# A change to a kernel

A Trainium2 kernel in Tile for eight cores. Each change is traced through the code before it is run; then its result is given, and at the end why.

## The inputs

From the reference program:

~~~python
kernel_name = 'mk_adj_resnorm_d1_adj_r2_eda5fe'
~~~

The reference program's inputs, by name, type and shape, before any split over the cores:

~~~text
x: bfloat16 [64, 128, 512]
adj: bfloat16 [64, 128, 128]
L0_gnn_n2e_q_w: bfloat16 [512, 512]
L0_gnn_n2e_q_b: bfloat16 [512]
L0_gnn_n2e_k_w: bfloat16 [512, 512]
L0_gnn_n2e_k_b: bfloat16 [512]
L0_gnn_n2e_v_w: bfloat16 [512, 512]
L0_gnn_n2e_v_b: bfloat16 [512]
L0_gnn_e2n_q_w: bfloat16 [512, 512]
L0_gnn_e2n_q_b: bfloat16 [512]
L0_gnn_e2n_k_w: bfloat16 [512, 512]
L0_gnn_e2n_k_b: bfloat16 [512]
L0_gnn_e2n_v_w: bfloat16 [512, 512]
L0_gnn_e2n_v_b: bfloat16 [512]
L0_gnn_norm1_g: bfloat16 [512]
L0_gnn_norm1_b: bfloat16 [512]
L0_gnn_norm2_g: bfloat16 [512]
L0_gnn_norm2_b: bfloat16 [512]
L0_gnn_norm3_g: bfloat16 [512]
L0_gnn_norm3_b: bfloat16 [512]
L0_gnn_ffn_w1: bfloat16 [2048, 512]
L0_gnn_ffn_b1: bfloat16 [2048]
L0_gnn_ffn_w2: bfloat16 [512, 2048]
L0_gnn_ffn_b2: bfloat16 [512]
~~~

## The kernel

This version passes the check below.

~~~python
from concourse import mybir
import concourse.bass as bass
import concourse.replica_groups as rg
from concourse.libnrt import PhysicalAddress
from concourse.masks import make_identity
BF = mybir.dt.bfloat16
F32 = mybir.dt.float32
ACT = mybir.ActivationFunctionType
OP = mybir.AluOpType
AX = mybir.AxisListType
ADD_MIN = None
NG = 8
P = 128
D = 512
H = 8
EPS = 1e-5
NEG = -1e30
T0 = 4
def input_shard_spec():
    ax = ("core_a", "core_b", "hbm")
    pre = "L0_gnn_"
    spec = {"x": (ax, None, None), "adj": (ax, None, None)}
    for nme in ("e2n_q_w", "e2n_k_w", "e2n_v_w"):
        spec[pre + nme] = (ax[:2], ax[2])
    spec[pre + "ffn_w1"] = (ax, None)
    spec[pre + "ffn_w2"] = (None, ax)
    spec[pre + "ffn_b1"] = (ax,)
    return spec
def kernel(tc, ins, outs):
    nc = tc.nc
    out = outs[0][:]
    W = {k[len("L0_gnn_"):]: v[:] for k, v in ins.items() if k.startswith("L0_gnn_")}
    x, adj = ins["x"][:], ins["adj"][:]
    import contextlib
    es = contextlib.ExitStack()
    with es:
        const = es.enter_context(tc.sbuf_pool(name="const", bufs=1))
        wp = es.enter_context(tc.sbuf_pool(name="wp", bufs=1))
        stg = es.enter_context(tc.sbuf_pool(name="stg", bufs=1))
        act = es.enter_context(tc.sbuf_pool(name="act", bufs=2))
        att = es.enter_context(tc.sbuf_pool(name="att", bufs=2))
        sml = es.enter_context(tc.sbuf_pool(name="sml", bufs=4))
        ps_s = es.enter_context(tc.psum_pool(name="ps_s", bufs=4))
        ps_t = es.enter_context(tc.psum_pool(name="ps_t", bufs=2))
        ps_m = es.enter_context(tc.psum_pool(name="ps_m", bufs=2))
        dram = es.enter_context(tc.tile_pool(name="dram", bufs=1, space=bass.MemoryType.DRAM))
        idb = const.tile([P, P], BF, name="idb")
        make_identity(nc, idb[:])
        warm = const.tile([P, 1], F32, name="warm")
        nc.vector.memset(warm[:], 0.0)
        wz = const.tile([P, D], BF, name="wz")
        nc.vector.memset(wz[:], 0.0)
        epst = const.tile([P, 1], F32, name="epst")
        nc.vector.memset(epst[:], EPS)
        mhalf = const.tile([P, 1], F32, name="mhalf")
        nc.gpsimd.memset(mhalf[:], -0.5)
        xn = const.tile([P, NG, D], BF, name="xn")
        xr = x.rearrange("g p f -> p g f")
        stage = act.tile([P, 16, D], BF, name="stage", tag="hT", bufs=1)
        def wsrc(name):
            return W[name].rearrange("(c p) i -> p c i", p=P)
        rowsA = ["n2e_q_b", "n2e_k_b"]
        rowsB = ["e2n_q_b", "e2n_k_b", "norm1_g", "norm1_b", "norm2_g", "norm2_b", "ffn_b1"]
        NA, NR = 8, 4 * 6 + 2 + 8
        NB = NR - NA
        vrowA = const.tile([NA, P], BF, name="vrowA")
        vrowB = att.tile([P, 4, P], BF, name="vrowB", tag="bb", bufs=1)[0:NB, 0, :]
        col = {}
        def load_rows(names, t, r0, base, eng):
            for nme in names:
                n = W[nme].shape[0] // P
                eng.dma_start(out=t[r0 - base:r0 - base + n, :], in_=W[nme].rearrange("(c p) -> c p", p=P))
                col[nme] = r0
                r0 += n
        bc = {}
        def load_bc(nme, eng):
            t = const.tile([P, D], BF, name="bc_" + nme)
            eng.dma_start(out=t[:], in_=W[nme].unsqueeze(0).to_broadcast([P, D]))
            bc[nme] = t
        xT = [const.tile([P, 4, D], BF, name=f"xT{h}") for h in range(2)]
        wT = {}
        for nme in ["n2e_q_w", "n2e_k_w", "n2e_v_w"]:
            wT[nme] = wp.tile([P, 4, D], BF, name="T_" + nme)
        WE, WF = 768, 2052
        mineE = wp.tile([P, WE], BF, name="mineE")
        mineF = wp.tile([P, WF], BF, name="mineF")
        allE = wp.tile([P, 8, WE], BF, name="allE")
        allF = wp.tile([P, 8, WF], BF, name="allF")
        raw = stage[:, 0:2, :].rearrange("p a (b f) -> p (a b) f", f=256)
        def load_T(dst, src):
            nc.sync.dma_start_transpose(out=dst, in_=src)
        xrows = x.rearrange("g p f -> (g p) f")
        load_rows(rowsA, vrowA, 0, 0, nc.scalar)
        load_T(xT[0][:, :, 0:256], xrows[0:256, :])
        load_T(wT["n2e_q_w"][:], W["n2e_q_w"])
        load_T(wT["n2e_k_w"][:], W["n2e_k_w"])
        adn = const.tile([P, NG, P], BF, name="adn")
        nc.scalar.dma_start(out=adn[:], in_=adj.rearrange("g p f -> p g f"))
        load_bc("n2e_v_b", nc.scalar)
        load_T(wT["n2e_v_w"][:], W["n2e_v_w"])
        load_T(xT[0][:, :, 256:512], xrows[256:512, :])
        sE = stg.tile([P, 3, 256], BF, name="sE")
        for k, nme in enumerate(("e2n_k_w", "e2n_v_w", "e2n_q_w")):
            nc.scalar.dma_start(out=sE[:, k, :], in_=W[nme])
        load_T(raw, W["ffn_w1"])
        load_T(mineF[:, 1024:2048].rearrange("p (c o) -> p c o", c=2), W["ffn_w2"])
        load_rows(rowsB, vrowB, NA, NA, nc.sync)
        nc.sync.dma_start(out=xn[:, 4:8, :], in_=xr[:, 4:8, :])
        nc.sync.dma_start(out=xn[:, 0:4, :], in_=xr[:, 0:4, :])
        for nme in ["e2n_v_b", "norm2_g", "norm2_b", "ffn_b2", "norm3_g", "norm3_b"]:
            load_bc(nme, nc.sync)
        PE, DVE, SCA, POOL, SP = (mybir.EngineType.PE, mybir.EngineType.DVE, mybir.EngineType.Activation, mybir.EngineType.Pool,
                                  mybir.EngineType.SP)
        evi = [0]
        def evac(dst, src):
            evi[0] += 1
            if evi[0] % 3 == 0:
                nc.scalar.activation(dst, src, ACT.Copy)
            else:
                nc.vector.tensor_copy(dst, src)
        vcol = const.tile([P, NR], F32, name="vcol")
        vcolb = const.tile([P, NR], BF, name="vcolb")
        def do_vcol(vrow, r0, n):
            pt = ps_t.tile([P, 8, P], BF, name="tp", tag="tp")
            nc.tensor.transpose(pt[:, 0, 0:n], vrow, idb[0:n, 0:n])
            nc.vector.tensor_copy(vcol[:, r0:r0 + n], pt[:, 0, 0:n])
            nc.vector.tensor_copy(vcolb[:, r0:r0 + n], pt[:, 0, 0:n])
        def vc(nme, c):
            k = col[nme] + c
            return vcol[:, k:k + 1]
        def w1_lhs(ic, f):
            return allF[:, f // 2, ic * 256 + (f % 2) * P:ic * 256 + (f % 2) * P + P]
        def w2_rhs(f):
            return allF[:, f // 2, 1024 + (f % 2) * D:1024 + (f % 2) * D + D]
        def k2_lhs(ic, oc):
            return allE[:, 2 * oc + ic // 2, (ic % 2) * 384:(ic % 2) * 384 + P]
        def v2_rhs(ic):
            return allE[:, ic // 2::2, (ic % 2) * 384 + P:(ic % 2) * 384 + 256]
        def q2_lhs(ic, oc):
            return allE[:, 2 * oc + ic // 2, (ic % 2) * 384 + 256:(ic % 2) * 384 + 384]
        def n2e_lhs(nme):
            return lambda ic, oc: wT[nme][:, ic, oc * P:(oc + 1) * P]
        mB = const.tile([P, NG, P], BF, name="mB")
        mBT = const.tile([P, NG, P], BF, name="mBT")
        r3 = const.tile([P, NG, D], BF, name="r3")
        b1r = const.tile([P, 8, 4], BF, name="b1r")
        b1c = const.tile([P, 16], F32, name="b1c")
        k2b = const.tile([P, 4], F32, name="k2b")
        v2b = const.tile([P, D], F32, name="v2b")
        cb2 = const.tile([P, D], BF, name="cb2")
        qT = [act.tile([P, 4, D], BF, name="qT", tag="qT") for h in range(2)]
        kT = [act.tile([P, 4, D], BF, name="kT", tag="kT") for h in range(2)]
        q2T = [act.tile([P, 4, D], BF, name="q2T", tag="q2T") for h in range(2)]
        k2T = [act.tile([P, 4, D], BF, name="k2T", tag="k2T") for h in range(2)]
        n1T = [act.tile([P, 4, D], BF, name="n1T", tag="n1T") for h in range(2)]
        n2T = [act.tile([P, 4, D], BF, name="n2T", tag="n2T") for h in range(2)]
        def xT_units(h):
            def one(g):
                pt = ps_t.tile([P, 4, 2, P], BF, name="tp", tag="tp")
                for k in range(2):
                    for c in range(4):
                        nc.tensor.transpose(pt[:, c, k, :], xn[:, h * 4 + g + k, c * P:(c + 1) * P], idb[:])
                evac(xT[h][:, :, g * P:(g + 2) * P], pt[:].rearrange("p c k f -> p c (k f)"))
            return [lambda g=g: one(g) for g in (0, 2)]
        def do_masks():
            nc.vector.tensor_scalar(out=mB[:], in0=adn[:], scalar1=0.0, scalar2=NEG, op0=OP.is_le, op1=OP.mult)
            pt = ps_t.tile([P, NG, P], BF, name="tp", tag="tp")
            for g in range(NG):
                nc.tensor.transpose(pt[:, g, :], mB[:, g, :], idb[:])
            nc.vector.tensor_copy(mBT[:], pt[:])
        def proj_units(dst, wt, src, bias, pr):
            ts = slice(pr * 256, pr * 256 + 256)
            def one(o2):
                pm = ps_m.tile([P, 2, 256], F32, name="mm", tag="mm")
                for k in range(2):
                    for ic in range(4):
                        nc.tensor.matmul(pm[:, k, :], lhsT=wt(ic, o2 * 2 + k), rhs=src[:, ic, ts],
                                         start=(ic == 0), stop=(ic == 3))
                for k in range(2):
                    nc.scalar.activation(dst[:, o2 * 2 + k, ts], pm[:, k, :], ACT.Identity, bias=bias(o2 * 2 + k))
            return [lambda o2=o2: one(o2) for o2 in range(2)]
        def e2n_bias():
            b0 = col["norm1_b"]
            bb = att.tile([P, 4, P], BF, name="bb", tag="bb", bufs=1)
            nc.gpsimd.tensor_copy(out=bb[:], in_=vcolb[:, b0:b0 + 4].unsqueeze(2).to_broadcast([P, 4, P]))
            pm = ps_m.tile([P, D], F32, name="mm", tag="mm")
            for oc in range(4):
                for ic in range(4):
                    nc.tensor.matmul(pm[:, oc:oc + 1], lhsT=k2_lhs(ic, oc), rhs=vcolb[:, b0 + ic:b0 + ic + 1],
                                     start=(ic == 0), stop=(ic == 3))
            kb = col["e2n_k_b"]
            nc.vector.tensor_tensor(out=k2b[:], in0=pm[:, 0:4], in1=vcol[:, kb:kb + 4], op=OP.add)
            pm = ps_m.tile([P, D], F32, name="mm", tag="mm")
            for ic in range(4):
                nc.tensor.matmul(pm[:], lhsT=bb[:, ic, :], rhs=v2_rhs(ic), start=(ic == 0), stop=(ic == 3))
            nc.vector.tensor_tensor(out=v2b[:], in0=pm[:], in1=bc["e2n_v_b"][:], op=OP.add)
        def e2n_gain(ic):
            kv = allE[:, ic // 2::2, (ic % 2) * 384:(ic % 2) * 384 + 256]
            nc.vector.tensor_scalar(out=kv, in0=kv, scalar1=vc("norm1_g", ic), scalar2=None, op0=OP.mult)
        def prep_E():
            pt = ps_t.tile([P, 8, P], BF, name="tp", tag="tp")
            for j in range(2):
                for k in range(3):
                    nc.tensor.transpose(pt[:, 3 * j + k, :], sE[:, k, j * P:(j + 1) * P], idb[:])
            nc.vector.tensor_copy(mineE[:], pt[:, 0:6, :].rearrange("p a b -> p (a b)"))
        def prep_F():
            b0, kb = col["norm2_b"], col["ffn_b1"]
            pm = ps_m.tile([P, D], F32, name="mm", tag="mm")
            for c in range(2):
                for ic in range(4):
                    nc.tensor.matmul(pm[:, c:c + 1], lhsT=raw[:, ic, c * P:(c + 1) * P],
                                     rhs=vcolb[:, b0 + ic:b0 + ic + 1], start=(ic == 0), stop=(ic == 3))
            b1 = sml.tile([P, 2], F32, name="b1", tag="b1")
            nc.vector.tensor_tensor(out=b1[:], in0=pm[:, 0:2], in1=vcol[:, kb:kb + 2], op=OP.add)
            nc.vector.tensor_copy(mineF[:, 2048:2050], b1[:])
            nc.vector.tensor_tensor(out=mineF[:, 2050:2052], in0=b1[:], in1=mineF[:, 2048:2050], op=OP.subtract)
            for ic in range(4):
                nc.vector.tensor_scalar(out=mineF[:, ic * 256:(ic + 1) * 256], in0=raw[:, ic, :],
                                        scalar1=vc("norm2_g", ic), scalar2=None, op0=OP.mult)
        class Att:
            def __init__(self, kind, g):
                self.kind, self.g = kind, g
                self.normed = False
                self.hf, self.gi = divmod(g, 4)
                self.ts = slice(self.gi * P, (self.gi + 1) * P)
                if kind == 1:
                    self.q, self.k, self.mask, self.wv, self.src = qT[self.hf], kT[self.hf], mBT, (lambda ic: wT["n2e_v_w"][:, ic, :]), xT[self.hf]
                else:
                    self.q, self.k, self.mask, self.wv, self.src = q2T[self.hf], k2T[self.hf], mB, v2_rhs, n1T[self.hf]
            def scores(self):
                self.sc = [ps_s.tile([P, 4, P], F32, name="sc", tag="sc") for _ in range(2)]
                self.nmx = sml.tile([P, H], F32, name="nmx", tag="nmx")
                self.sm = sml.tile([P, H], F32, name="sm", tag="sm")
                for a in range(2):
                    r = slice(64 * a, 64 * a + 64)
                    for c in range(4):
                        nc.tensor.matmul(self.sc[a][:, c, :], lhsT=self.q[r, c, self.ts], rhs=self.k[r, c, self.ts],
                                         start=True, stop=True)
            def maskmax(self, half):
                for c in (2 * half, 2 * half + 1):
                    for a in range(2):
                        h = 2 * c + a
                        nc.vector.tensor_tensor_reduce(out=self.sc[a][:, c, :], in0=self.sc[a][:, c, :],
                                                       in1=self.mask[:, self.g, :], scale=-0.125, scalar=3e38,
                                                       op0=OP.add, op1=OP.min, accum_out=self.nmx[:, h:h + 1])
            def vproj(self, pool, tag):
                self.v = att.tile([P, D], BF, name="v", tag="v", bufs=3)
                pm = pool.tile([P, D], F32, name="pv", tag=tag)
                for ic in range(4):
                    nc.tensor.matmul(pm[:], lhsT=self.src[:, ic, self.ts], rhs=self.wv(ic),
                                     start=(ic == 0), stop=(ic == 3))
                vb = bc["n2e_v_b"] if self.kind == 1 else v2b
                nc.vector.tensor_tensor(out=self.v[:], in0=pm[:], in1=vb[:], op=OP.add)
            def exp(self, a):
                if a == 0:
                    self.w = att.tile([P, 2, 4, P], BF, name="w", tag="w")
                for c in range(4):
                    h = 2 * c + a
                    nc.scalar.activation(self.w[:, a, c, :], self.sc[a][:, c, :], ACT.Exp, bias=self.nmx[:, h:h + 1],
                                         scale=-1.0, accum_out=self.sm[:, h:h + 1])
            def wtrans_dma(self, a):
                if a == 0:
                    self.wt = att.tile([P, 2, 4, P], BF, name="wt", tag="wt")
                nc.sync.dma_start_transpose(out=self.wt[:, a], in_=self.w[:, a].rearrange("p c f -> p (c f)"))
            def wtrans(self):
                self.pt = ps_t.tile([P, 2, 4, P], BF, name="tp", tag="tp")
                for a in range(2):
                    for c in range(4):
                        nc.tensor.transpose(self.pt[:, a, c, :], self.w[:, a, c, :], idb[:])
                self.wt = att.tile([P, 2, 4, P], BF, name="wt", tag="wt")
                nc.vector.tensor_copy(self.wt[:], self.pt[:])
            def recip(self):
                self.rs = sml.tile([P, H], F32, name="rs", tag="rs")
                nc.vector.reciprocal(self.rs[:], self.sm[:])
            def av(self, pool, tag):
                self.pav = pool.tile([P, H, 64], F32, name="av", tag=tag)
                for h in range(H):
                    nc.tensor.matmul(self.pav[:, h, :], lhsT=self.wt[:, h % 2, h // 2, :],
                                     rhs=self.v[:, h * 64:(h + 1) * 64], start=True, stop=True)
            def zmul(self):
                self.z = att.tile([P, D], F32, name="z", tag="z")
                nc.vector.tensor_tensor(out=self.z[:].rearrange("p (h d) -> p h d", h=H), in0=self.pav[:],
                                        in1=self.rs[:].unsqueeze(2).to_broadcast([P, H, 64]), op=OP.mult)
            def resid(self):
                nc.gpsimd.tensor_tensor(out=self.z[:], in0=self.z[:], in1=xn[:, self.g, :], op=OP.add)
            def bn(self):
                if self.normed:
                    return
                self.normed = True
                self.mv = sml.tile([P, 2], F32, name="mv", tag="mv")
                self.rstd = sml.tile([P, 1], F32, name="rstd", tag="rstd")
                ln_stats(self.z[:], self.mv, self.rstd)
            def apply(self):
                self.n = att.tile([P, D], BF, name="n1", tag="n1")
                nc.vector.tensor_scalar(out=self.n[:], in0=self.z[:], scalar1=self.mv[:, 0:1], scalar2=self.rstd[:],
                                        op0=OP.subtract, op1=OP.mult)
            def to_T(self, dma):
                dst = (n1T if self.kind == 1 else n2T)[self.hf][:, :, self.ts]
                if dma:
                    nc.sync.dma_start_transpose(out=dst, in_=self.n[:])
                    return
                pt = ps_t.tile([P, 4, P], BF, name="tp", tag="tp")
                for c in range(4):
                    nc.tensor.transpose(pt[:, c, :], self.n[:, c * P:(c + 1) * P], idb[:])
                nc.vector.tensor_copy(dst, pt[:])
            def mk_r3(self):
                if self.kind == 2:
                    g = self.g
                    nc.gpsimd.tensor_tensor(out=r3[:, g, :], in0=self.n[:], in1=bc["norm2_g"][:], op=OP.mult)
                    nc.gpsimd.tensor_tensor(out=r3[:, g, :], in0=r3[:, g, :], in1=cb2[:], op=OP.add)
        def ln_stats_act(z, mv, rstd):
            st = sml.tile([P, 6], F32, name="st", tag="st")
            nc.vector.bn_stats(st[:], z)
            nc.vector.bn_aggr(mv[:], st[:])
            sd = sml.tile([P, 1], F32, name="sd", tag="sd")
            nc.scalar.activation(sd[:], mv[:, 1:2], ACT.Sqrt, bias=epst[:])
            return sd
        def ln_stats(z, mv, rstd):
            st = sml.tile([P, 6], F32, name="st", tag="st")
            nc.vector.bn_stats(st[:], z)
            nc.vector.bn_aggr(mv[:], st[:])
            nc.gpsimd.tensor_scalar(out=rstd[:], in0=mv[:, 1:2], scalar1=EPS, scalar2=None, op0=OP.add)
            nc.gpsimd.tensor_tensor(out=rstd[:], in0=rstd[:], in1=mhalf[:], op=OP.pow)
        def ln(z, dst):
            mv = sml.tile([P, 2], F32, name="mv", tag="mv")
            rstd = sml.tile([P, 1], F32, name="rstd", tag="rstd")
            ln_stats(z, mv, rstd)
            nc.vector.tensor_scalar(out=dst, in0=z, scalar1=mv[:, 0:1], scalar2=rstd[:], op0=OP.subtract, op1=OP.mult)
        def run(units):
            for u in units:
                u()
        fq = []
        def fill(n):
            for _ in range(n):
                if fq:
                    fq.pop(0)()
        order = [(1, g) for g in range(NG)] + [(2, g) for g in range(NG)]
        jobs = [Att(k, g) for k, g in order]
        def J(i):
            return jobs[i] if 0 <= i < len(jobs) else None
        hTs = [None, None]
        def ffn1_units(hf):
            hTs[hf] = act.tile([P, 16, D], BF, name="hT", tag="hT", bufs=1)
            def one(f, pr):
                ts = slice(pr * 256, pr * 256 + 256)
                pm = ps_m.tile([P, 256], F32, name="mm", tag="mm")
                for ic in range(4):
                    nc.tensor.matmul(pm[:], lhsT=w1_lhs(ic, f), rhs=n2T[hf][:, ic, ts],
                                     start=(ic == 0), stop=(ic == 3))
                nc.scalar.activation(hTs[hf][:, f, ts], pm[:], ACT.Gelu, bias=b1c[:, f:f + 1])
            return [lambda f=f, pr=pr: one(f, pr) for pr in range(2) for f in range(16)]
        zf = [None] * NG
        def ffn2_units(g, pool, tag, ident):
            hf, gi = divmod(g, 4)
            st = {}
            def piece(q):
                if q == 0:
                    st["pm"] = pool.tile([P, D], F32, name="y", tag=tag)
                    if ident:
                        nc.tensor.matmul(st["pm"][:], lhsT=idb[:], rhs=r3[:, g, :], start=True, stop=False)
                for f in range(q * 4, q * 4 + 4):
                    nc.tensor.matmul(st["pm"][:], lhsT=hTs[hf][:, f, gi * P:(gi + 1) * P], rhs=w2_rhs(f),
                                     start=(f == 0 and not ident), stop=(f == 15))
                if q == 3 and ident:
                    zf[g] = st["pm"]
                elif q == 3:
                    zf[g] = att.tile([P, D], F32, name="zf", tag="zf", bufs=4)
                    nc.vector.tensor_tensor(out=zf[g][:], in0=st["pm"][:], in1=r3[:, g, :], op=OP.add)
            return [lambda q=q: piece(q) for q in range(4)]
        def slot(t, f1=1, f2=1):
            a, b, c, d = J(t), J(t - 1), J(t - 2), J(t - 3)
            dma = t >= T0
            if not dma:
                if a:
                    a.scores()
                if b:
                    b.exp(0)
                    b.exp(1)
                if a:
                    a.maskmax(0)
                if c:
                    c.av(ps_m, "mm")
                    c.zmul()
                    c.resid()
                if d:
                    d.apply()
                    d.mk_r3()
                if a:
                    a.vproj(ps_m, "mm")
                    a.maskmax(1)
                fill(f1)
                if c:
                    c.bn()
                if d:
                    d.to_T(False)
                if b:
                    b.wtrans()
                    b.recip()
                fill(f2)
                return
            pool, tag = ps_t, "tp"
            if a:
                a.scores()
            if b:
                b.exp(0)
                b.wtrans_dma(0)
                b.exp(1)
                b.wtrans_dma(1)
            if a:
                a.maskmax(0)
                a.vproj(pool, tag)
                a.maskmax(1)
            if d:
                d.bn()
            if c:
                c.av(pool, tag)
            fill(f1)
            if c:
                c.zmul()
                c.resid()
            if d:
                d.apply()
                d.to_T(True)
                d.mk_r3()
            if b:
                b.recip()
            fill(f2)
        def xb(g):
            nc.vector.tensor_tensor(out=xn[:, g, :], in0=xn[:, g, :], in1=bc["norm3_b"][:], op=OP.add)
        class Fin:
            def __init__(self, g):
                self.g = g
            def s1(self):
                g = self.g
                self.mv = sml.tile([P, 2], F32, name="mv", tag="mv")
                self.rstd = sml.tile([P, 1], F32, name="rstd", tag="rstd")
                if g < 4:
                    ln_stats(zf[g][:], self.mv, self.rstd)
                else:
                    self.sd = ln_stats_act(zf[g][:], self.mv, self.rstd)
            def s2(self):
                g = self.g
                n3 = att.tile([P, D], BF, name="n3", tag="n1")
                nc.vector.scalar_tensor_tensor(out=n3[:], in0=zf[g][:], scalar=self.mv[:, 0:1], in1=bc["norm3_g"][:],
                                               op0=OP.subtract, op1=OP.mult)
                if g >= 4:
                    nc.vector.reciprocal(self.rstd[:], self.sd[:])
                self.t = att.tile([P, D], BF, name="t", tag="t")
                nc.vector.scalar_tensor_tensor(out=self.t[:], in0=n3[:], scalar=self.rstd[:], in1=xn[:, g, :],
                                               op0=OP.mult, op1=OP.add)
                self.mv2 = sml.tile([P, 2], F32, name="mv2", tag="mv2")
                self.rstd2 = sml.tile([P, 1], F32, name="rstd2", tag="rstd2")
                if g < 4:
                    ln_stats(self.t[:], self.mv2, self.rstd2)
                else:
                    self.sd2 = ln_stats_act(self.t[:], self.mv2, self.rstd2)
            def s3(self):
                if self.g >= 4:
                    nc.vector.reciprocal(self.rstd2[:], self.sd2[:])
                nc.vector.tensor_scalar(out=r3[:, self.g, :], in0=self.t[:], scalar1=self.mv2[:, 0:1],
                                        scalar2=self.rstd2[:], op0=OP.subtract, op1=OP.mult)
            def s4(self):
                g = self.g
                y = r3[:, g, :]
                for arm in tc.SwitchCoreId([mybir.EngineType.Pool, mybir.EngineType.SP], n=128):
                    lg = arm.logical
                    r = lg % 8
                    base = lg - r
                    root = PhysicalAddress.from_phys(rg.logical_to_physical_core_id(base, arm.node_id_4), node_id=arm.node_id_4)
                    if r == 0:
                        nc.sync.dma_start(out=out[g], in_=y)
                        if g == 0:
                            cc.wait_entry_barrier(synchronizes=[recv[g][:]])
                        tot = 0
                        for k in range(1, 8):
                            ph = rg.logical_to_physical_core_id(base + k, arm.node_id_4)
                            tot += bin(rg.get_dma_mask_from_physical(ph, root.phys)).count("1")
                        cc.wait_inc(cc.sems[g], tot, acquire=[recv[g][:]])
                        dst = out.rearrange("(r g) p f -> r g p f", g=NG)[1:8, g]
                        nc.sync.dma_start(out=dst, in_=recv[g][:])
                    else:
                        cc.remote_dma(recv[g][r - 1], y, remote_sem=cc.sems[g], pid=root.pnc, routing_id=root.rid,
                                      dma_engine_mask=rg.get_dma_mask_from_physical(arm.pa.phys, root.phys))
        recv = [dram.tile([7, P, D], BF, name=f"recv{g}") for g in range(NG)]
        with tc.collective(replica_groups=[list(range(8))], shared_outs=[allE[:], allF[:]] + [r[:] for r in recv],
                           sems=NG + 2) as cc, tc.manual_schedule(engines={PE, DVE, SCA, POOL, SP}):
            def qk(p):
                h, pr = divmod(p, 2)
                return (proj_units(qT[h], n2e_lhs("n2e_q_w"), xT[h], lambda c: vc("n2e_q_b", c), pr)
                        + proj_units(kT[h], n2e_lhs("n2e_k_w"), xT[h], lambda c: vc("n2e_k_b", c), pr))
            def qk2(p):
                h, pr = divmod(p, 2)
                return (proj_units(q2T[h], q2_lhs, xT[h], lambda c: vc("e2n_q_b", c), pr)
                        + proj_units(k2T[h], k2_lhs, n1T[h], lambda c: k2b[:, c:c + 1], pr))
            nc.scalar.activation(warm[:], warm[:], ACT.Exp)
            pw = ps_s.tile([P, D], F32, name="pw", tag="sc")
            for _ in range(8):
                nc.tensor.matmul(pw[:], lhsT=wz[:, 0:P], rhs=wz[:], start=True, stop=True)
            do_vcol(vrowA[:], 0, NA)
            run(qk(0))
            do_masks()
            fq += qk(1)
            slot(0, 1, 1)
            prep_E()
            do_vcol(vrowB, NA, NB)
            prep_F()
            inc = cc.remote_dma_broadcast_einops(allE[:], mineE[:], remote_sem=cc.sems[NG], repeat="R p f -> S p R f")
            cc.wait_inc(cc.sems[NG], inc, acquire=[allE[:]])
            inc = cc.remote_dma_broadcast_einops(allF[:], mineF[:], remote_sem=cc.sems[NG + 1], repeat="R p f -> S p R f")
            cc.wait_inc(cc.sems[NG + 1], inc, acquire=[allF[:]])
            fq += xT_units(1) + qk(2)
            slot(1, 2, 1)
            nc.gpsimd.tensor_tensor(out=cb2[:], in0=bc["norm2_b"][:], in1=bc["ffn_b2"][:], op=OP.add)
            slot(2, 2, 1)
            fq += qk(3)
            nc.sync.dma_start(out=b1r[:], in_=allF[:, :, 2048:2052])
            slot(3, 1, 1)
            e2n_bias()
            e2n_gain(0)
            slot(4)
            e2n_gain(1)
            e2n_gain(2)
            slot(5)
            e2n_gain(3)
            nc.vector.tensor_tensor(out=b1c[:].rearrange("p (r c) -> p r c", c=2), in0=b1r[:, :, 0:2],
                                    in1=b1r[:, :, 2:4], op=OP.add)
            for p in range(4):
                fq += qk2(p)
                slot(6 + 2 * p)
                slot(7 + 2 * p)
            slot(14)
            fq += ffn1_units(0)
            fill(99)
            for g in range(4):
                xb(g)
                fq += ffn2_units(g, ps_m, "mm", False)
            fin = [Fin(g) for g in range(NG)]
            slot(15, 1, 2)
            slot(16, 1, 3)
            fin[0].s1()
            slot(17, 1, 3)
            fin[0].s2()
            fin[1].s1()
            slot(18, 5, 0)
            fin[0].s3()
            fin[0].s4()
            fin[1].s2()
            hu = ffn1_units(1)
            run(hu[:3])
            fin[2].s1()
            fin[1].s3()
            fin[1].s4()
            fin[2].s2()
            fin[3].s1()
            run(hu[3:6])
            fin[2].s3()
            fin[2].s4()
            fin[3].s2()
            run(hu[6:9])
            fin[3].s3()
            fin[3].s4()
            for g in range(4, NG):
                xb(g)
            run(hu[9:])
            for g in range(4, NG):
                run(ffn2_units(g, ps_s, "sc", True))
                fin[g].s1()
                fin[g].s2()
                fin[g].s3()
                fin[g].s4()
~~~

## The check

Each version is built for the chip and then run in the instruction-level simulator with its race detector on. The run must end, and the outputs must be finite and agree with the reference within bounds. A version can fail by a data race, a semaphore race, a deadlock, NaN or inf, wrong values, a read of memory that it has not written, or a refusal by the build. The simulator fills memory that was never written with NaN and refuses most reads of bytes that still belong to an earlier tile. Tile gives a tile its slot at its first write; tiles of one tag take their slots in the order in which the code first writes them, while other ready work may be reordered; a deadlock over slots is found when the kernel is built.

## Change 1, to the kernel above

~~~diff
--- before.py
+++ after.py
@@ -91,17 +91,17 @@
             nc.sync.dma_start_transpose(out=dst, in_=src)
         xrows = x.rearrange("g p f -> (g p) f")
         load_rows(rowsA, vrowA, 0, 0, nc.scalar)
+        adn = const.tile([P, NG, P], BF, name="adn")
+        sE = stg.tile([P, 3, 256], BF, name="sE")
         load_T(xT[0][:, :, 0:256], xrows[0:256, :])
         load_T(wT["n2e_q_w"][:], W["n2e_q_w"])
         load_T(wT["n2e_k_w"][:], W["n2e_k_w"])
-        adn = const.tile([P, NG, P], BF, name="adn")
-        nc.scalar.dma_start(out=adn[:], in_=adj.rearrange("g p f -> p g f"))
-        load_bc("n2e_v_b", nc.scalar)
+        nc.sync.dma_start(out=adn[:], in_=adj.rearrange("g p f -> p g f"))
         load_T(wT["n2e_v_w"][:], W["n2e_v_w"])
         load_T(xT[0][:, :, 256:512], xrows[256:512, :])
-        sE = stg.tile([P, 3, 256], BF, name="sE")
+        load_bc("n2e_v_b", nc.scalar)
         for k, nme in enumerate(("e2n_k_w", "e2n_v_w", "e2n_q_w")):
-            nc.scalar.dma_start(out=sE[:, k, :], in_=W[nme])
+            nc.sync.dma_start(out=sE[:, k, :], in_=W[nme])
         load_T(raw, W["ffn_w1"])
         load_T(mineF[:, 1024:2048].rearrange("p (c o) -> p c o", c=2), W["ffn_w2"])
         load_rows(rowsB, vrowB, NA, NA, nc.sync)
@@ -183,17 +183,20 @@
             b0 = col["norm1_b"]
             bb = att.tile([P, 4, P], BF, name="bb", tag="bb", bufs=1)
             nc.gpsimd.tensor_copy(out=bb[:], in_=vcolb[:, b0:b0 + 4].unsqueeze(2).to_broadcast([P, 4, P]))
-            pm = ps_m.tile([P, D], F32, name="mm", tag="mm")
-            for oc in range(4):
+            def keys():
+                pm = ps_m.tile([P, D], F32, name="mm", tag="mm")
+                for oc in range(4):
+                    for ic in range(4):
+                        nc.tensor.matmul(pm[:, oc:oc + 1], lhsT=k2_lhs(ic, oc), rhs=vcolb[:, b0 + ic:b0 + ic + 1],
+                                         start=(ic == 0), stop=(ic == 3))
+                kb = col["e2n_k_b"]
+                nc.vector.tensor_tensor(out=k2b[:], in0=pm[:, 0:4], in1=vcol[:, kb:kb + 4], op=OP.add)
+            def values():
+                pm = ps_m.tile([P, D], F32, name="mm", tag="mm")
                 for ic in range(4):
-                    nc.tensor.matmul(pm[:, oc:oc + 1], lhsT=k2_lhs(ic, oc), rhs=vcolb[:, b0 + ic:b0 + ic + 1],
-                                     start=(ic == 0), stop=(ic == 3))
-            kb = col["e2n_k_b"]
-            nc.vector.tensor_tensor(out=k2b[:], in0=pm[:, 0:4], in1=vcol[:, kb:kb + 4], op=OP.add)
-            pm = ps_m.tile([P, D], F32, name="mm", tag="mm")
-            for ic in range(4):
-                nc.tensor.matmul(pm[:], lhsT=bb[:, ic, :], rhs=v2_rhs(ic), start=(ic == 0), stop=(ic == 3))
-            nc.vector.tensor_tensor(out=v2b[:], in0=pm[:], in1=bc["e2n_v_b"][:], op=OP.add)
+                    nc.tensor.matmul(pm[:], lhsT=bb[:, ic, :], rhs=v2_rhs(ic), start=(ic == 0), stop=(ic == 3))
+                nc.vector.tensor_tensor(out=v2b[:], in0=pm[:], in1=bc["e2n_v_b"][:], op=OP.add)
+            return [keys, values]
         def e2n_gain(ic):
             kv = allE[:, ic // 2::2, (ic % 2) * 384:(ic % 2) * 384 + 256]
             nc.vector.tensor_scalar(out=kv, in0=kv, scalar1=vc("norm1_g", ic), scalar2=None, op0=OP.mult)
@@ -343,7 +346,8 @@
             hTs[hf] = act.tile([P, 16, D], BF, name="hT", tag="hT", bufs=1)
             def one(f, pr):
                 ts = slice(pr * 256, pr * 256 + 256)
-                pm = ps_m.tile([P, 256], F32, name="mm", tag="mm")
+                pool, tag = ((ps_m, "mm"), (ps_t, "tp"))[f % 2]
+                pm = pool.tile([P, 256], F32, name="mf", tag=tag)
                 for ic in range(4):
                     nc.tensor.matmul(pm[:], lhsT=w1_lhs(ic, f), rhs=n2T[hf][:, ic, ts],
                                      start=(ic == 0), stop=(ic == 3))
@@ -367,7 +371,7 @@
                     zf[g] = att.tile([P, D], F32, name="zf", tag="zf", bufs=4)
                     nc.vector.tensor_tensor(out=zf[g][:], in0=st["pm"][:], in1=r3[:, g, :], op=OP.add)
             return [lambda q=q: piece(q) for q in range(4)]
-        def slot(t, f1=1, f2=1):
+        def slot(t, f1=1, f2=1, f0=0):
             a, b, c, d = J(t), J(t - 1), J(t - 2), J(t - 3)
             dma = t >= T0
             if not dma:
@@ -412,6 +416,7 @@
                 a.maskmax(1)
             if d:
                 d.bn()
+            fill(f0)
             if c:
                 c.av(pool, tag)
             fill(f1)
@@ -514,19 +519,20 @@
             slot(2, 2, 1)
             fq += qk(3)
             nc.sync.dma_start(out=b1r[:], in_=allF[:, :, 2048:2052])
+            fq += e2n_bias()
             slot(3, 1, 1)
-            e2n_bias()
+            slot(4, 1, 1)
+            slot(5, 1, 2)
             e2n_gain(0)
-            slot(4)
             e2n_gain(1)
-            e2n_gain(2)
-            slot(5)
-            e2n_gain(3)
             nc.vector.tensor_tensor(out=b1c[:].rearrange("p (r c) -> p r c", c=2), in0=b1r[:, :, 0:2],
                                     in1=b1r[:, :, 2:4], op=OP.add)
             for p in range(4):
                 fq += qk2(p)
                 slot(6 + 2 * p)
+                if p == 0:
+                    e2n_gain(2)
+                    e2n_gain(3)
                 slot(7 + 2 * p)
             slot(14)
             fq += ffn1_units(0)
@@ -535,10 +541,10 @@
                 xb(g)
                 fq += ffn2_units(g, ps_m, "mm", False)
             fin = [Fin(g) for g in range(NG)]
-            slot(15, 1, 2)
-            slot(16, 1, 3)
+            slot(15, 1, 1, 1)
+            slot(16, 0, 0, 4)
             fin[0].s1()
-            slot(17, 1, 3)
+            slot(17, 0, 0, 4)
             fin[0].s2()
             fin[1].s1()
             slot(18, 5, 0)
~~~

### Trace

1. Hunks in order.
 - Loads: `adn` and `sE` are allocated earlier and move to `nc.sync`; `load_bc("n2e_v_b", nc.scalar)` moves later.
 - `e2n_bias` still copies `bb` at call time, but returns `[keys, values]`, two units with tag "mm", which write `k2b` and `v2b`.
 - `ffn1_units.one` alternates ("mm", ps_m) and ("tp", ps_t) by `f % 2`.
 - `slot` gains `f0=0` with `fill(f0)` before `c.av`.
 - Schedule: `fq += e2n_bias()` before `slot(3, 1, 1)`; `slot(4, 1, 1)`, `slot(5, 1, 2)`; `e2n_gain(0)` and `(1)` after slot 5, `(2)` and `(3)` between slots 6 and 7.
 - Tail: slots 15, 16 and 17 take new fill counts.

2. Loads. `adn` is written by one sync DMA and read by `do_masks`; `sE` is written by three and read by `prep_E`. Both writes precede the reads in the program under the same names, and Tile supplies the waits. The destinations are SBUF and the sources DRAM, with no cast visible. `n2e_v_b` is still loaded before `vproj` of job 0. Nothing is lost here.

3. `bb` shares tag "bb", bufs=1, with `vrowB`. The last reader of `vrowB` is the transpose in `do_vcol(vrowB, NA, NB)`, before slot 1. The Pool copy into `bb` is now traced before slot 3, still after that reader. Its input `vcolb` is written by the same `do_vcol`. The slot is free to pass over.

4. The queue now decides when `keys` and `values` run, so it is counted by hand. `qk(p)` is 2 + 2 = 4 units and `xT_units(1)` is 2.
 - `fq += qk(1)`: 4. `slot(0, 1, 1)` pops 2, leaving 2.
 - `fq += xT_units(1) + qk(2)`: 8. `slot(1, 2, 1)` pops 3, leaving 5.
 - `slot(2, 2, 1)` pops 3, leaving 2 (the k units of qk(2)).
 - `fq += qk(3)`: 6. `fq += e2n_bias()`: 8.
 - `slot(3, 1, 1)` pops the two k units of qk(2), leaving 6.
 - `slot(4, 1, 1)` pops two q units of qk(3), leaving 4.
 - `slot(5, 1, 2)` pops two k units of qk(3) and `keys`, leaving 1: `values`.
 The old version had 6, 4, 2 and 0 after the corresponding points, so it entered the loop with an empty queue. The new one enters with one unit over.

5. Are the n2e scores still served? Job 4 at slot 4 needs qk(2), finished in slot 3. Job 6 at slot 6 needs qk(3), finished in slot 5. Both are in time.

6. Does `values` read the raw weights? `v2_rhs(ic)` returns `allE[:, ic // 2::2, (ic % 2) * 384 + P:...+ 256]`. `e2n_gain(ic)` multiplies columns `(ic % 2) * 384` to `+ 256` of the same chunks in place, so it covers both k and v. Gains 0 and 1 are issued after slot 5, and `values` is popped only in slot 6. Its matmuls for ic = 0 and 1 therefore see gained v, while `bb` carries norm1_b that should meet raw v. `v2b` gets norm1_g multiplied into half of its sum. This is ordered, hence no race, and is finite. How far it is off depends on norm1_g and norm1_b, whose values the printed lines do not give.

7. `keys` runs in slot 5 ahead of every gain, so `k2b` is right and is written before any k unit of `qk2`.

8. The loop, with the leftover unit. `qk2(p)` is q o2=0, q o2=1, k o2=0, k o2=1.
 - p = 0: the queue is `values`, q0, q1, k0, k1 (5). `slot(6)` pops `values` and q0. Gains 2 and 3 follow. `slot(7)` pops q1 and k0. Left: k1.
 - p = 1: `fq += qk2(1)` gives 5, with k1 of qk2(0) at the head. `slot(8)` begins with `a.scores()`, before any fill.
 Job 8 is `order[8]` = (2, 0): `self.k = k2T[0]`, `ts = 0:128`. `scores` runs `for c in range(4)` with `rhs=self.k[r, c, self.ts]`.

9. Which bytes of `k2T[0]` exist at that point? The only writer is the activation `dst[:, o2 * 2 + k, ts]`, `ts = 0:256` for pr 0. k0 wrote chunks 0 and 1. Chunks 2 and 3 are written by k1, still queued; it is popped by `fill(f1)` later in slot 8. The matmuls for c = 2 and 3, both a halves, read columns 0:128 of chunks never written. Tag "k2T" has two slots for two tiles, so nobody else filled them.

10. Could the scheduler move k1 ahead of the read? `tc.manual_schedule(engines={PE, DVE, SCA, POOL, SP})` names PE and the scalar engine, and the read is traced before the write. Dependencies follow that order, so k1's write becomes a WAR behind the read. The read finds the NaN fill on every schedule. The same shift recurs: at slot 10, k1 of qk2(1) is still queued while job 10 reads columns 256:384 of `k2T[0]`.

11. The q side: q0 and q1 ran in slots 6 and 7, so `q2T[0]` is complete for job 8. Only the keys are late.

12. Remaining places. FFN1 with "tp": a [P, 256] F32 tile is 1 KiB per partition, within the 2 KiB bank the Trainium skill's PSUM page gives as a matmul output's limit. Each is read by one Gelu and released. The tail: 16 ffn2 units are popped as 3 in slot 15, 4 in 16, 4 in 17 and 5 in 18. `fin[0].s1()` follows 7 pops (4 needed) and `fin[1].s1()` follows 11 (8 needed). This part holds.

13. Weighing. The `v2b` error in step 6 is traced earlier but only shifts finite values and shows at the output comparison. The read of unwritten `k2T[0]` chunks at job 8's scores is certain and is met while the run is under way; NaN in the scores would be its consequence. The forecast is a read of never-written memory at slot 8.

Verdict before the run: it reads memory that it has not written, or goes out of bounds (chance of passing: 3 in 100).

### Result

The version read memory that it had not written, or went out of bounds.

~~~text
concourse.bass_interp.WorkerFailure: Worker process crashed during simulation: 1 (exit code 1), 2 (exit code 1), 3 (exit code 1), 4 (exit code 1), 5 (exit code 1), 6 (exit code 1), 7 (exit code 1), 8 (exit code 1)
Worker 1 raised RuntimeError: Attempt to read data for sbuf tensor k2T_203 (id: 49) accessed memory that's uninitialized
(The other workers' errors are in this exception's `raised`, and on stderr.)
~~~

## Trying a fix

Steps 4, 8 and 9 found this: the uninitialized `k2T_203` is `k2T[0]`, read by job 8 one unit early. `fq += e2n_bias()` set it off, with only one extra pop, in `slot(5, 1, 2)`. Two bias units need two extra pops; one more there also cures step 6, since `values` then precedes every gain.

~~~diff
--- before.py
+++ after.py
@@ -523,5 +523,5 @@
             slot(3, 1, 1)
             slot(4, 1, 1)
-            slot(5, 1, 2)
+            slot(5, 1, 3)
             e2n_gain(0)
             e2n_gain(1)
~~~

The queue holds 6, 4 and 0 units after slots 3, 4 and 5, so each `qk2(p)` finishes in its own two slots and `k2T` is complete before its scores. Gains 2 and 3 still precede the first k unit, which moves to slot 7. The extra unit uses the two rotating "mm" slots with PE before DVE, so a cycle is unlikely. The remaining risk is a second fault hidden in the moved loads or the tail. Chance of passing: 91 in 100.

The patched version passed the check.

The run confirms that the check passes with one more pop in slot 5; the patched version was not run on a chip. The patch cures the fault and keeps each hunk, giving up only `values` as filler in slot 6. Its forecast says the first k unit "moves to slot 7", but step 8 already had `slot(7)` pop k0. The new `f0` argument, as `slot(5, 1, 2, 1)`, would be another place. No run tested a hunk alone.

## Why change 1 failed

The rule comes from the code: the pops must run every unit that writes the bytes before their read is traced, because Tile orders a read only behind writes traced before it. In `slot(8)` the scores come ahead of every fill, so here those units must be popped by the end of slot 7. The original kernel called `e2n_bias()` directly, outside the queue, so it entered the loop with an empty queue and `slot(8)` found all of `qk2(0)` done. On a chip, the scores would use whatever bytes lay there.

The trace in hindsight. The forecast was right. Steps 4, 8 and 9 decided it, and they hold. The result agrees with step 10's answer that the scheduler could not bring the k unit forward. The failing run stopped at a read, so the NaN scores of step 13 were not shown. Step 6's second fault is traced ahead of that read, but no outputs were compared to show it; its size rests on norm1_g and norm1_b, which are not printed. The patched version does not have it, since `values` is popped in slot 5, before `e2n_gain(0)`.

To carry over. When a direct call becomes units on a shared fill queue, recount pushes and pops slot by slot up to each reader. One leftover unit delays every later writer on that queue until extra pops make up for it, and it may also pass an in-place update of its own operand.
